# A change to a kernel

A Trainium2 kernel in Tile for eight cores. Each change is traced through the code before it is run; then its result is given, and at the end why.

## The inputs

From the reference program:

~~~python
kernel_name = 'mk_conv_attn_hybrid_d2_conv_nchw512_r2_86bd14'
~~~

The reference program's inputs, by name, type and shape, before any split over the cores:

~~~text
x: bfloat16 [4, 256, 32, 32]
L0_conv_norm_gamma: bfloat16 [256]
L0_conv_norm_beta: bfloat16 [256]
L0_conv_wq: bfloat16 [256, 256]
L0_conv_bq: bfloat16 [256]
L0_conv_wk: bfloat16 [256, 256]
L0_conv_bk: bfloat16 [256]
L0_conv_wv: bfloat16 [256, 256]
L0_conv_bv: bfloat16 [256]
L0_conv_wp: bfloat16 [256, 256]
L0_conv_bp: bfloat16 [256]
L1_attn_q_w: bfloat16 [256, 256]
L1_attn_k_w: bfloat16 [256, 256]
L1_attn_v_w: bfloat16 [256, 256]
L1_attn_o_w: bfloat16 [256, 256]
L1_attn_gate_w: bfloat16 [512, 256]
L1_attn_up_w: bfloat16 [512, 256]
L1_attn_down_w: bfloat16 [256, 512]
L1_attn_norm1_w: bfloat16 [256]
L1_attn_norm2_w: bfloat16 [256]
L1_ffn_gate_w: bfloat16 [8, 256]
L1_ffn_w1: bfloat16 [8, 1024, 256]
L1_ffn_b1: bfloat16 [8, 1024]
L1_ffn_w2: bfloat16 [8, 256, 1024]
L1_ffn_b2: bfloat16 [8, 256]
~~~

## The kernel

This version passes the check below. Parts that the changes do not touch are left out, as marked.

~~~python
import numpy as np
import concourse.bass as bass
import concourse.tile as tile
from concourse import mybir
from concourse.libnrt import (
    TRN2_NUM_CORES_PER_NODE as NODE,
    PhysicalAddress,
    get_dma_mask_from_physical,
    logical_to_physical_core_id,
)
F32 = mybir.dt.float32
F16 = mybir.dt.float16
BF16 = mybir.dt.bfloat16
I32 = mybir.dt.int32
NTL = 15
NOV = NTL - 8
U32 = mybir.dt.uint32
ALU = mybir.AluOpType
ACTF = mybir.ActivationFunctionType
AX = mybir.AxisListType
P = 128
MX = 1.0 - 1e-5
EPS32 = 1.1920928955078125e-07
QK_MAX = 1.05
EK_MIN = 0.8
def input_shard_spec():
    return {
        "x": (("core_a", "core_b"), None, None, None),
        "L1_attn_q_w": (("core_a", "core_b", "hbm"), None),
# ... lines 30 to 38 left out
def kernel(tc, ins, outs):
# ... lines 40 to 42 left out
    from contextlib import ExitStack
    ident_np = np.eye(P, dtype=np.float32)
    grp_np = np.zeros((P, P), np.float32)
    for i in range(P):
        grp_np[i, (i // 8) * 8:(i // 8) * 8 + 8] = 1.0 / 8
    vis_np = np.zeros((2, P, 4), np.float32)
    for c in range(2):
        for s in range(4):
            vis_np[c, :, s] = (c + s) & 1
    ident_d = nc.inline_tensor(ident_np, name="ident_d")
    grp_d = nc.inline_tensor(grp_np, name="grp_d")
    vis_d = nc.inline_tensor(vis_np, name="vis_d")
    with ExitStack() as st:
        sb = st.enter_context(tc.sbuf_pool(name="sb", bufs=1))
        psctx = ExitStack()
        ps = psctx.enter_context(tc.psum_pool(name="ps", bufs=1))
        sactx = ExitStack()
        pool = {"cur": sactx.enter_context(tc.sbuf_pool(name="sbA", bufs=1))}
        KEEP = {"vis", "ident_f", "ident", "identb", "ones", "one8", "tri", "iota8", "iotaj", "iotas", "iotan", "dl", "thr", "tokid",
                "mhalf", "xm", "i8f", "wk_", "r4", "r4i", "b1T", "w_b2", "wmgT", "t1", "mv1", "every"}
        def T(shape, dt=F32, name=None, tag=None, bufs=None):
            kw = {}
            if bufs is not None:
                kw["bufs"] = bufs
            return (sb if name in KEEP else pool["cur"]).tile(shape, dt, name=name, tag=tag or name, **kw)
        def PA(shape, dt=F32, name="pa"):
            return ps.tile(shape, dt, name=name, tag="pa", bufs=2)
        def PB(shape, dt=F32, name="pb"):
            return ps.tile(shape, dt, name=name, tag="pb", bufs=2)
        def PW(shape, dt=F32, name="pw"):
            return ps.tile(shape, dt, name=name, tag="pw", bufs=2)
        def p2p(arm):
            first = arm.logical - arm.logical % 8
            me = arm.pa.phys
            def send(cl, dst, src, sem, to):
                there = logical_to_physical_core_id(first + to, arm.node_id_4, trn_type="TRN2")
                pa = PhysicalAddress.from_phys(there, node_id=arm.node_id_4)
                mask = get_dma_mask_from_physical(me, there)
                cl.remote_dma(dst, src, remote_sem=sem, pid=pa.pnc, routing_id=pa.rid, dma_engine_mask=mask)
                return bin(mask).count("1")
            return arm.logical % 8, send
        pid = nc.partition_id()
        c_idx = pid % 2
# ... lines 86 to 91 left out
        def load_col(name, eng):
            t = T([P, 2], BF16, "c_" + name)
            with nc.allow_non_contiguous_dma(reason="tiny"):
                eng.dma_start(out=t[:], in_=ins[name].rearrange("(r p) -> p r", p=P), allow_slow_non_contiguous=True)
            return t
        def load_row(name):
            t = T([1, 256], BF16, "r_" + name)
            nc.gpsimd.dma_start(out=t[:], in_=ins[name].rearrange("(a b) -> a b", a=1))
            return t
        def load_w(name, rows, cols, eng, src=None, tag=None):
            t = T([P, rows // P, cols], BF16, "w_" + name, tag=tag)
            s = ins[name] if src is None else src
            eng.dma_start(out=t[:], in_=s.rearrange("(r p) c -> p r c", p=P))
            return t
        grp = T([P, P], F32, "grp")
        nc.scalar.dma_start(out=grp[:], in_=grp_d[:, :])
        ident_f = T([P, P], F32, "ident_f")
        nc.scalar.dma_start(out=ident_f[:], in_=ident_d[:, :])
        gamma = load_col("L0_conv_norm_gamma", nc.scalar)
        beta = load_col("L0_conv_norm_beta", nc.scalar)
# ... lines 112 to 117 left out
        mhalf = T([P, 16], F32, "mhalf")
        nc.gpsimd.memset(mhalf[:], -0.5)
        bp_row = load_row("L0_conv_bp")
        vis = T([P, 4], F32, "vis")
# ... lines 122 to 138 left out
        b2_sb = T([8, 256], BF16, "w_b2")
# ... lines 140 to 170 left out
        for src, dst, eng in ((xsb, xo, nc.gpsimd), (hn, hno, nc.vector)):
# ... lines 172 to 175 left out
        identb = T([P, P], BF16, "identb")
        nc.vector.tensor_copy(identb[:], ident_f[:])
        ident = T([P, P], F16, "ident")
# ... lines 179 to 183 left out
        ones = T([P, P], F16, "ones")
        nc.vector.memset(ones[:], 1.0)
        one8 = T([P, 8], F32, "one8")
        nc.vector.memset(one8[:], 1.0)
        tri = T([P, P], F16, "tri")
# ... lines 189 to 191 left out
        iota8 = T([P, 8], F32, "iota8")
        nc.gpsimd.iota(iota8[:], pattern=[[1, 8]], base=0, channel_multiplier=0, allow_small_or_imprecise_dtypes=True)
        iotaj = T([P, NOV], F32, "iotaj")
        nc.gpsimd.iota(iotaj[:], pattern=[[1, NOV]], base=0, channel_multiplier=0, allow_small_or_imprecise_dtypes=True)
        iotan = T([P, P], F16, "iotan")
        nc.gpsimd.iota(iotan[:], pattern=[[1, P]], base=-1024, channel_multiplier=0, allow_small_or_imprecise_dtypes=True)
        iotas = T([P, NOV * P], F16, "iotas")
        nc.gpsimd.iota(iotas[:], pattern=[[1, NOV * P]], base=0, channel_multiplier=0, allow_small_or_imprecise_dtypes=True)
        thr = T([P, 4], F32, "thr")
        nc.gpsimd.iota(thr[:], pattern=[[P, 4]], base=0, channel_multiplier=0, allow_small_or_imprecise_dtypes=True)
        tokid = T([P, 4], F32, "tokid")
        nc.gpsimd.iota(tokid[:], pattern=[[P, 4]], base=0, channel_multiplier=1, allow_small_or_imprecise_dtypes=True)
        evac_flip = [0]
        evac_last = [None]
        def evac(dst, src):
            evac_flip[0] ^= 1
            if evac_flip[0]:
                evac_last[0] = nc.vector.tensor_copy(dst, src)
            else:
                evac_last[0] = nc.scalar.copy(dst, src)
        def transpose_w(src, R, C, dst, alloc=None):
            per = max(1, 8 // R)
            for c0 in range(0, C, per):
                n = min(per, C - c0)
                pt = (alloc or PW)([P, n, R * P], BF16, "ptw")
                for i in range(n):
                    for r in range(R):
                        nc.tensor.transpose(pt[:, i, r * P:(r + 1) * P], src[:, r, (c0 + i) * P:(c0 + i + 1) * P], identb[:])
                evac(dst[:, c0:c0 + n], pt[:])
        wpT = T([P, 2, 256], F16, "wpT")
        transpose_w(wp0, 2, 2, wpT, PB)
        WT = T([P, 2, 256], F16, "WT")
# ... lines 224 to 228 left out
        AT = T([P, 2, 256], F16, "AT")
# ... lines 230 to 255 left out
        wall = T([P, 8, 640], F16, "wall")
        with tc.collective(replica_groups=groups, shared_outs=[wall[:]], sems=1, stream="ws") as cc_:
            (recv,) = cc_.sems
            cc_.remote_dma_broadcast_einops(wall[:], wown[:], remote_sem=recv, repeat="R p f -> S p R f")
            cc_.wait_inc(recv, 16, acquire=[wall[:]])
        wat = [wall[:, :, d * P:(d + 1) * P].rearrange("p r (w c) -> p w r c", w=4) for d in range(2)]
        wgu = T([P, 2, 2, 512], F16, "wgu")
# ... lines 263 to 295 left out
        def conv_score(s):
            pS = conv_ps[s] = PA([P, 1024])
            for hf in range(2):
                for ck in range(2):
                    nc.tensor.matmul(pS[:, hf * 512:(hf + 1) * 512], qp[:, ck, s * P:(s + 1) * P], hn[:, ck, hf * 512:(hf + 1) * 512], start=(ck == 0), stop=(ck == 1))
        def conv_softmax(s):
            pS = conv_ps.pop(s)
            nm = T([P, 1], F32, "nm", bufs=2)
            nc.vector.tensor_reduce(nm[:], pS[:], AX.X, ALU.max, negate=True)
            pe_ = T([P, 1024], F16, "pexp", bufs=3)
            den = T([P, 1], F32, "den", bufs=4)
            nc.scalar.activation(pe_[:], pS[:], ACTF.Exp, bias=nm[:], accum_out=den[:])
            conv_sm[s] = pe_, den
        def conv_tr(s):
            pe_ = conv_sm[s][0]
            pT = PB([P, 8, P], F16, "pT")
            for j in range(8):
                nc.tensor.transpose(pT[:, j], pe_[:, j * P:(j + 1) * P], ident[:])
            pTs = T([P, 8, P], F16, "pTs", bufs=2)
            nc.vector.tensor_copy(pTs[:], pT[:])
            conv_tr_[s] = pTs
# ... lines 317 to 382 left out
        wmgT = T([P, 2, 8], F16, "wmgT")
# ... lines 384 to 436 left out
        KV = 1024 + 4 * 264
# ... lines 438 to 476 left out
        tc.add_manual_dep(op.ins, vlast.ins.name, mybir.DependencyInfo(mybir.DependencyClass.Sync, mybir.DependencyReason.DATA))
        tc.add_manual_dep(op.ins, klast.ins.name, mybir.DependencyInfo(mybir.DependencyClass.Sync, mybir.DependencyReason.DATA))
# ... lines 479 to 484 left out
        psctx = ExitStack()
        ps = psctx.enter_context(tc.psum_pool(name="psB", bufs=1, reuse_waits="tile"))
        def PC(shape, dt=F32, name="pc"):
            return ps.tile(shape, dt, name=name, tag="pc", bufs=4)
        ln = T([P, 4, 256], F32, "ln", tag="g7")
        for s in range(4):
            op = nc.vector.tensor_scalar(ln[:, s], t0[:, s], mvt[:, s, 0:1], rr[:, 0, s:s + 1], ALU.subtract, ALU.mult)
            tc.add_manual_dep(op.ins, vlast.ins.name, mybir.DependencyInfo(mybir.DependencyClass.NoSync, mybir.DependencyReason.DATA))
# ... lines 493 to 499 left out
        h2T = T([P, 2, 512], F16, "h2T", tag="chan", bufs=2)
        x1 = T([P, 4, 256], F32, "x1", tag="g1")
        y1 = T([P, 4, 256], F32, "y1", tag="g3")
# ... lines 503 to 506 left out
        def oproj_slot(s):
            bank = PC([P, 512], F32, "ob")
            p1 = bank[:, 0:128].bitcast(F16)
            po = bank[:, 128:384]
            p2 = bank[:, 384:512].bitcast(F16)
            for d in range(2):
                nc.tensor.transpose(p1[:, d * P:(d + 1) * P], att[:, s, d * P:(d + 1) * P], ident[:])
            nc.vector.tensor_copy(aT[:, :, s * P:(s + 1) * P], p1.rearrange("p (d t) -> p d t", d=2))
            for d in range(2):
                nc.tensor.matmul(po, aT[:, d, s * P:(s + 1) * P], wat[d][:, 3], start=(d == 0), stop=(d == 1), skip_group_check=True)
            nc.vector.tensor_add(x1[:, s], po, ln[:, s])
            jk = T([P, 512], F32, "junk", bufs=3)
            nc.scalar.activation(jk[:, :256], x1[:, s], ACTF.Square, accum_out=ss2[:, s:s + 1])
            nc.vector.tensor_scalar(r3[:, s:s + 1], ss2[:, s:s + 1], 1.0 / 256, EPS32, ALU.mult, ALU.add)
            nc.scalar.activation(r3[:, s:s + 1], r3[:, s:s + 1], ACTF.Ln)
            r3_exp.append(nc.scalar.activation(r3[:, s:s + 1], r3[:, s:s + 1], ACTF.Exp, scale=-0.5))
            nc.vector.scalar_tensor_tensor(h2[:, s], x1[:, s], r3[:, s:s + 1], w2b[:], ALU.mult, ALU.mult)
            nc.gpsimd.tensor_add(y1[:, s], x1[:, s], t0[:, s])
            for d in range(2):
                nc.tensor.transpose(p2[:, d * P:(d + 1) * P], h2[:, s, d * P:(d + 1) * P], ident[:])
            nc.vector.tensor_copy(h2T[:, :, s * P:(s + 1) * P], p2.rearrange("p (d t) -> p d t", d=2))
        def exact_attention():
            kvs2 = (kv_own, kv_oth)
            hmask = T([P, 4], F32, "hmask")
            nc.vector.memset(hmask[:], 0.0)
            for hh in range(4):
                nc.vector.memset(hmask[32 * hh:32 * hh + 32, hh:hh + 1], 1.0)
            lim = T([P, 2, 4], F32, "lim")
            nc.vector.tensor_copy(lim[:, 0], tokid[:])
            nc.vector.scalar_tensor_tensor(lim[:, 1], vis[:], float(P), thr[:], ALU.mult, ALU.add)
            nc.vector.tensor_scalar(lim[:, 1], lim[:, 1], -0.5, None, ALU.add)
            with tc.For_i(0, 2) as d:
                kd = T([P, 2, 512], F16, "kd", tag="hno")
                ksq = T([P, 2, 512], F32, "ksq", tag="vraw")
                vd = T([P, 2, 4, P], F16, "vd", tag="qp")
                for a, t in enumerate(kvs2):
                    nc.vector.tensor_copy(kd[:, a], t[:, bass.ds(d * 512, 512)])
                    v4 = t[:, 1024:].rearrange("p (s h d) -> p s h d", s=4, h=8)[:, :, bass.ds(d * 4, 4)]
                    rek = T([P, 4, 4], F32, "rek", bufs=2)
                    nc.vector.reciprocal(rek[:], v4[:, :, :, 32])
                    nc.vector.tensor_mul(vd[:, a].rearrange("p s (h d) -> p s h d", h=4), v4[:, :, :, 0:32], rek[:].unsqueeze(3).to_broadcast([P, 4, 4, 32]))
                nc.vector.tensor_mul(ksq[:], kd[:], kd[:])
                with tc.For_i(0, 4) as s:
                    qc = T([P, P], F16, "qc", tag="halfq")
                    nc.vector.tensor_copy(qc[:], qT[:].rearrange("p d t -> p (d t)")[:, bass.ds(d * 512 + s * P, P)])
                    msk = T([P, 2, 512], F32, "msk", tag="w_L1_ffn_w2")
                    for a in range(2):
                        nc.vector.tensor_scalar(msk[:, a], iotas[:, 0:512], lim[:, a, bass.ds(s, 1)], -1e30, ALU.is_gt, ALU.mult)
                    with tc.For_i(0, 4) as hh:
                        qh = T([P, P], F16, "qh")
                        nc.vector.tensor_scalar(qh[:], qc[:], hmask[:, bass.ds(hh, 1)], None, ALU.mult)
                        half = T([P, P], F32, "halfneg")
                        nc.vector.tensor_scalar(half[:], hmask[:, bass.ds(hh, 1)].to_broadcast([P, P]), -0.5, None, ALU.mult)
                        vh = T([P, 2, 4, 32], F16, "vh")
                        for a in range(2):
                            nc.vector.tensor_copy(vh[:, a], vd[:, a, :, bass.ds(hh * 32, 32)])
                        pS = PA([P, 2, 512])
                        for a in range(2):
                            nc.tensor.matmul(pS[:, a], qh[:], kd[:, a], start=True, stop=False, skip_group_check=True)
                            nc.tensor.matmul(pS[:, a], half[:], ksq[:, a], start=False, stop=True, skip_group_check=True)
                        Sx = T([P, 2, 512], F32, "Sx", tag="qkraw")
                        nc.vector.tensor_add(Sx[:], pS[:], msk[:])
                        nmx = T([P, 1], F32, "nmx", bufs=2)
                        nc.vector.tensor_reduce(nmx[:], Sx[:], AX.XY, ALU.max, negate=True)
                        nc.vector.tensor_scalar(nmx[:], nmx[:], esc, None, ALU.mult)
                        ex = T([P, 2, 512], F16, "ex", tag="pexp", bufs=3)
                        dn = T([P, 1], F32, "dn", bufs=2)
                        nc.scalar.activation(ex[:], Sx[:], ACTF.Exp, scale=esc, bias=nmx[:], accum_out=dn[:])
                        pT = PC([P, 2, 4, P], F16, "pTx")
                        for a in range(2):
                            for sk in range(4):
                                nc.tensor.transpose(pT[:, a, sk], ex[:, a, sk * P:(sk + 1) * P], ident[:])
                        eT = T([P, 2, 4, P], F16, "eT", tag="pTs", bufs=2)
                        nc.vector.tensor_copy(eT[:], pT[:])
                        po = PC([P, 32], F32, "pox")
                        for a in range(2):
                            for sk in range(4):
                                nc.tensor.matmul(po[:], eT[:, a, sk], vh[:, a, sk], start=(a == 0 and sk == 0), stop=(a == 1 and sk == 3))
                        nc.vector.reciprocal(dn[:], dn[:])
                        nc.vector.tensor_scalar(att[:].rearrange("p a b -> p (a b)")[:, bass.ds(s * 256 + d * P + hh * 32, 32)], po[:], dn[:], None, ALU.mult)
        units = []
        for srci in range(2):
            for sk in range(4):
                for hl in ((0, 1), (2, 3), (4, 5), (6, 7)) if sk < 2 else ((0, 4, 1, 5), (2, 6, 3, 7)):
                    units.append((srci, sk, hl))
        kvs = (kv_own, kv_oth)
        scores = {}
        def score(u):
# ... lines 595 to 597 left out
            kT = kvs[srci][:, 0:1024].rearrange("p (d t) -> p d t", d=2)
            pS = PA([P, nh, 1024 // nh])
            half = nh // 2
            for i in range(half):
                for k in (i, i + half):
                    hd = hl[k]
                    d, hh = hd // 4, hd % 4
                    nc.tensor.matmul(pS[:, k, 0:n], kT[32 * hh:32 * hh + 32, d, sk * P:(sk + 1) * P], qT[32 * hh:32 * hh + 32, d, sk * P:512], start=True, stop=True, skip_group_check=True)
            scores[u] = pS
        safe = T([P, 40], F16, "safe")
        qk2 = T([P, 4, 2], F32, "qk2")
        op = nc.gpsimd.tensor_mul(qk2[:], g[:], g[:])
        tc.add_manual_dep(op.ins, vlast_pool.ins.name, mybir.DependencyInfo(mybir.DependencyClass.NoSync, mybir.DependencyReason.DATA))
        nc.gpsimd.tensor_mul(qk2[:], qk2[:], ss[:])
        nc.gpsimd.tensor_scalar(safe[:, 0:8], qk2[:].rearrange("p a b -> p (a b)"), QK_MAX, None, ALU.is_le)
        nc.gpsimd.tensor_scalar(safe[:, 8:40], kv_oth[:, 1024:].rearrange("p (s d) -> p s d", d=33)[:, :, 32], EK_MIN, None, ALU.is_ge)
        nsafe = T([P, 1], F32, "nsafe")
        unsafe = T([P, 1], I32, "unsafe")
        score(0)
        score(1)
        for u, (srci, sk, hl) in enumerate(units):
            n = (4 - sk) * P
            nh = len(hl)
            vv = kvs[srci][:, 1024:].rearrange("p (s h d) -> p s h d", s=4, h=8)
            pS = scores.pop(u)
            pe2 = T([P, nh, 1024 // nh], F16, "pe2", bufs=4)
            nc.scalar.activation(pe2[:, :, 0:n], pS[:, :, 0:n], ACTF.Exp, scale=esc)
            if u + 2 < len(units):
                score(u + 2)
            if srci == 0:
                nc.vector.tensor_mul(pe2[:, :, 0:P], pe2[:, :, 0:P], trim[:].unsqueeze(1).to_broadcast([P, nh, P]))
            else:
                nc.vector.tensor_scalar(pe2[:, :, 0:P], pe2[:, :, 0:P], vis[:, sk:sk + 1], None, ALU.mult)
            for s in list(range(sk + 1, 4)) + [sk]:
                for i, hd in enumerate(hl):
                    last = srci == 1 and sk == s and hd == 7
                    nc.tensor.matmul(acc[s][:, hd], pe2[:, i, (s - sk) * P:(s - sk + 1) * P], vv[:, sk, hd], start=first[s], stop=last, skip_group_check=True)
                    first[s] = False
            if srci == 1 and hl[-1] == 7:
                if sk == 0:
                    nc.tensor.matmul(accs[0][:, 264:304], ones[:], safe[:], start=False, stop=True, skip_group_check=True)
                    nc.vector.tensor_reduce(nsafe[:], accs[0][:, 264:304], AX.X, ALU.add)
                    nc.vector.tensor_scalar(unsafe[:], nsafe[:], 40.0 * P - 0.5, None, ALU.is_lt)
                nc.vector.reciprocal(rd[:, sk], acc[sk][:, :, 32])
                nc.vector.tensor_mul(att[:, sk].rearrange("p (h d) -> p h d", h=8), acc[sk][:, :, 0:32], rd[:, sk].unsqueeze(2).to_broadcast([P, 8, 32]))
                oproj_slot(sk)
        viol = nc.values_load(unsafe[0:1, 0:1], engines=[mybir.EngineType.PE, mybir.EngineType.Activation, mybir.EngineType.DVE, mybir.EngineType.Pool, mybir.EngineType.SP], min_val=0, max_val=1)
        with tc.If(viol > 0, preferred_fallthrough_block=False, name="rowmax"):
            exact_attention()
            for s in range(4):
                oproj_slot(s)
        pre = nc.scalar.preload_act_table_set("silu_and_others")
        tc.add_manual_dep(pre.ins, r3_exp[-1].ins.name, mybir.DependencyInfo(mybir.DependencyClass.NoSync, mybir.DependencyReason.DATA))
        act = T([P, 4, 512], F16, "act", tag="g2")
        for f in range(4):
            pgu = PA([P, 2, 512])
            for i in range(2):
                for d in range(2):
                    nc.tensor.matmul(pgu[:, i], wgu[:, i, d, f * P:(f + 1) * P], h2T[:, d], start=(d == 0), stop=(d == 1))
            sg = T([P, 512], F32, "sg", tag="junk", bufs=3)
            silu = nc.scalar.activation(sg[:], pgu[:, 0], ACTF.Silu)
            nc.vector.tensor_mul(act[:, f], sg[:], pgu[:, 1])
        pre = nc.scalar.preload_act_table_set("natural_log_exp_and_others")
        tc.add_manual_dep(pre.ins, silu.ins.name, mybir.DependencyInfo(mybir.DependencyClass.NoSync, mybir.DependencyReason.DATA))
        t1 = T([P, 4, 256], F32, "t1")
        mv1 = T([P, 4, 2], F32, "mv1")
        r4 = T([P, 4], F32, "r4")
        r4i = T([P, 4], F32, "r4i")
        nmr4 = T([P, 4], F32, "nmr4")
        xm = T([P, 4, 256], F16, "xm")
        for s in range(4):
            pd = PC([P, 256])
            for f in range(4):
                nc.tensor.matmul(pd[:], act[:, f, s * P:(s + 1) * P], wall[:, :, 512 + 32 * f:544 + 32 * f], start=(f == 0), stop=(f == 3))
            nc.vector.tensor_add(t1[:, s], pd[:], y1[:, s])
            st6 = T([P, 6], F32, "st6", bufs=2)
            nc.vector.bn_stats(st6[:], t1[:, s])
            nc.vector.bn_aggr(mv1[:, s], st6[:])
            nc.vector.tensor_scalar(r4i[:, s:s + 1], mv1[:, s, 1:2], 1e-5, None, ALU.add)
            nc.scalar.activation(r4[:, s:s + 1], r4i[:, s:s + 1], ACTF.Ln)
            nc.scalar.activation(r4[:, s:s + 1], r4[:, s:s + 1], ACTF.Exp, scale=-0.5)
            nc.vector.scalar_tensor_tensor(nmr4[:, s:s + 1], mv1[:, s, 0:1], -1.0, r4[:, s:s + 1], ALU.mult, ALU.mult)
            nc.scalar.activation(xm[:, s], t1[:, s], ACTF.Identity, bias=nmr4[:, s:s + 1], scale=r4[:, s:s + 1])
        def to_chan(src, name):
            dst = T([P, 2, 512], F16, name, tag="chan", bufs=2)
            for d in range(2):
                pt = PC([P, 512], F16, "ptc")
                for s in range(4):
                    nc.tensor.transpose(pt[:, s * P:(s + 1) * P], src[:, s, d * P:(d + 1) * P], ident[:])
                evac(dst[:, d], pt[:])
            return dst
        xmT = to_chan(xm, "xmT")
        lg = T([P, 4, 8], F32, "lg")
        plg = PC([P, 4, 8])
        for s in range(4):
            for d in range(2):
                nc.tensor.matmul(plg[:, s], xmT[:, d, s * P:(s + 1) * P], wmgT[:, d], start=(d == 0), stop=(d == 1))
        nc.vector.tensor_copy(lg[:], plg[:])
        m8 = T([P, 4, 8], F32, "m8")
        i8 = T([P, 4, 8], U32, "i8")
        for s in range(4):
            nc.vector.max(m8[:, s], lg[:, s])
            nc.vector.max_index(i8[:, s], m8[:, s], lg[:, s])
        i8f = T([P, 4, 2], F32, "i8f")
        nc.vector.tensor_copy(i8f[:], i8[:, :, 0:2])
        dl = T([P, 4], F32, "dl")
        psctx.close()
        ps = st.enter_context(tc.psum_pool(name="ps2", bufs=1, reuse_waits="tile"))
        sactx.close()
        pool["cur"] = st.enter_context(tc.sbuf_pool(name="sbM", bufs=1, reuse_waits="tile"))
        o_nat = T([P, 8, 2, 512], BF16, "o_nat")
        nc.gpsimd.memset(o_nat[:].rearrange("p a b c -> p (a b c)").bitcast(F32), 0.0)
        def PB(shape, dt=F32, name="pb"):
            return ps.tile(shape, dt, name=name, tag="pb", bufs=3)
        oh = T([P, 4, 2, 8], F32, "oh")
        sel = T([P, 4, 8], F16, "sel")
        nc.vector.tensor_tensor(oh[:], iota8[:].unsqueeze(1).unsqueeze(1).to_broadcast([P, 4, 2, 8]), i8f[:].unsqueeze(3).to_broadcast([P, 4, 2, 8]), ALU.is_equal)
        nc.vector.tensor_add(sel[:], oh[:, :, 0], oh[:, :, 1])
        prk = PB([P, 5, 8])
        for t in range(4):
            nc.tensor.matmul(prk[:, t], tri[:], sel[:, t], start=True, stop=(t == 0), skip_group_check=True)
            for t2 in range(t):
                nc.tensor.matmul(prk[:, t], ones[:], sel[:, t2], start=False, stop=(t2 == t - 1), skip_group_check=True)
        for t in range(4):
            nc.tensor.matmul(prk[:, 4], ones[:], sel[:, t], start=(t == 0), stop=(t == 3), skip_group_check=True)
        nc.vector.tensor_sub(dl[:], m8[:, :, 0], m8[:, :, 1])
        eop = nc.scalar.activation(dl[:], dl[:], ACTF.Exp, scale=-1.0)
        pre = nc.scalar.preload_act_table_set("gelu_and_others")
        tc.add_manual_dep(pre.ins, eop.ins.name, mybir.DependencyInfo(mybir.DependencyClass.NoSync, mybir.DependencyReason.DATA))
        wk_ = T([P, 4, 2], F32, "wk_")
        dp = T([P, 4], F32, "dp")
        rkS = T([P, 4, 8], F32, "rkS")
        nc.vector.scalar_tensor_tensor(rkS[:], sel[:], -1024.0, prk[:, 0:4], ALU.mult, ALU.add)
        S = T([P, 4, NTL * P], F16, "S")
        CH = [(0, P), (P, P), (2 * P, 2 * P), (4 * P, 4 * P), (8 * P, 4 * P), (12 * P, 3 * P)]
        def build_S(ci, ts=range(4)):
            c0, n = CH[ci]
            for t in ts:
                if c0 < 8 * P:
                    for e in range(c0 // P, (c0 + n) // P):
                        nc.vector.tensor_scalar(S[:, t, e * P:(e + 1) * P], iotan[:], rkS[:, t, e:e + 1], None, ALU.is_equal)
                    continue
                o0 = c0 - 8 * P
                sb_ = T([P, 512], F16, "Sb", bufs=2)
                nc.vector.tensor_scalar(sb_[:, :n], iotas[:, o0:o0 + n], pos[:, t, 1:2], None, ALU.is_equal)
                nc.vector.tensor_scalar(S[:, t, c0:c0 + n], iotas[:, o0:o0 + n], pos[:, t, 0:1], None, ALU.is_equal)
                nc.vector.tensor_add(S[:, t, c0:c0 + n], S[:, t, c0:c0 + n], sb_[:, :n])
        build_S(0)
        R9 = T([P, 4, 9], F16, "R9")
        nc.vector.tensor_copy(R9[:, :, 0:1], tokid[:].unsqueeze(2))
        nc.vector.tensor_scalar(dp[:], dl[:], 1.0, None, ALU.add)
        nc.vector.reciprocal(wk_[:, :, 0], dp[:])
        nc.vector.tensor_mul(wk_[:, :, 1], dl[:], wk_[:, :, 0])
        tmpc = T([P, 4, 2, 8], F32, "tmpc")
        comb = T([P, 4, 8], F32, "comb")
        nc.vector.tensor_mul(tmpc[:], oh[:], wk_[:].unsqueeze(3).to_broadcast([P, 4, 2, 8]))
        nc.vector.tensor_add(comb[:], tmpc[:, :, 0], tmpc[:, :, 1])
        nc.vector.tensor_copy(R9[:, :, 1:9], comb[:])
        pos = T([P, 4, 2], F32, "pos")
        ohj = T([P, NOV, 8], F32, "ohj")
        eji = T([P, NOV], I32, "eji")
        ntot = T([P, 1], I32, "ntot")
        cnt = T([P, 5, 8], F32, "cnt")
        nc.vector.tensor_copy(cnt[:], prk[:])
        def overflow():
            cg = T([P, 8, 3], F32, "cg")
            nc.vector.tensor_tensor(cg[:], cnt[:, 4].unsqueeze(2).to_broadcast([P, 8, 3]), thr[:, 1:4].unsqueeze(1).to_broadcast([P, 8, 3]), ALU.is_gt)
            nt = T([P, 8], F32, "nt")
            nc.vector.tensor_reduce(nt[:], cg[:], AX.X, ALU.add)
            end = T([P, 8], F32, "end")
            nc.vector.tensor_tensor_scan(end[:], one8[:], nt[:], 0.0, ALU.mult, ALU.add)
            nc.vector.tensor_copy(ntot[:], end[:, 7:8])
            ij = iotaj[:].unsqueeze(2).to_broadcast([P, NOV, 8])
            le2 = T([P, NOV, 8], F32, "le2")
            nc.vector.tensor_tensor(le2[:], ij, end[:].unsqueeze(1).to_broadcast([P, NOV, 8]), ALU.is_ge)
            ej = T([P, NOV], F32, "ej")
            nc.vector.tensor_reduce(ej[:], le2[:], AX.X, ALU.add)
            nc.vector.tensor_scalar(eji[:], ej[:], 7.0, None, ALU.min)
            base = T([P, 8], F32, "base")
            nc.vector.tensor_sub(base[:], end[:], nt[:])
            none = T([P, 4, 8], F32, "none")
            nc.vector.tensor_scalar(none[:], cnt[:, 0:4], float(P) - 0.5, -4096.0, ALU.is_lt, ALU.mult)
            nc.vector.tensor_add(none[:], none[:], cnt[:, 0:4])
            z = T([P, 4, 8], F32, "z")
            nc.vector.tensor_scalar(base[:], base[:], -1.0, None, ALU.add)
            nc.vector.scalar_tensor_tensor(z[:], base[:].unsqueeze(1).to_broadcast([P, 4, 8]), float(P), none[:], ALU.mult, ALU.add)
            ohz = T([P, 4, 2, 8], F32, "ohz")
            nc.vector.tensor_mul(ohz[:], oh[:], z[:].unsqueeze(2).to_broadcast([P, 4, 2, 8]))
            nc.vector.tensor_reduce(pos[:], ohz[:], AX.X, ALU.add)
            nc.vector.tensor_scalar(base[:], base[:], 1.0, None, ALU.add)
            nc.vector.tensor_tensor(ohj[:], ij, base[:].unsqueeze(1).to_broadcast([P, NOV, 8]), ALU.is_ge)
            nc.vector.tensor_sub(ohj[:], ohj[:], le2[:])
        t1h = T([P, 4, 256], F16, "t1h", tag="tok16", bufs=2)
        nc.scalar.copy(t1h[:], t1[:])
        combT = T([8, 4, P], F16, "combT")
        pct = ps.tile([8, 4, P], F32, name="pct", tag="pb", bufs=3)
        for s in range(4):
            nc.tensor.transpose(pct[:, s], comb[:, s], ident_f[:])
        nc.scalar.copy(combT[:], pct[:])
        oacc = [ps.tile([P, 512], F32, name="oacc%d" % d, tag="oacc%d" % d, bufs=1) for d in range(2)]
        for d in range(2):
            nc.tensor.matmul(oacc[d][:], b2_sb[:, d * P:(d + 1) * P], combT[:].rearrange("p s t -> p (s t)"), start=True, stop=False, skip_group_check=True)
            for s in range(4):
                nc.tensor.matmul(oacc[d][:, s * P:(s + 1) * P], t1h[:, s, d * P:(d + 1) * P], ident[:], start=False, stop=False, skip_group_check=True)
        b1g = T([P, NOV, 8], F32, "b1g")
        def build_b1(j):
            evp = nc.gpsimd.value_load(eji[0:1, j:j + 1], min_val=0, max_val=7)
            nc.gpsimd.tensor_copy(b1g[:, j], b1T[:, bass.ds(evp * 8, 8)])
        C = T([P, NTL, 512], F16, "C", tag="g6c")
        xs = {}
        def gather(ci):
            c0, n = CH[ci]
            px = [PB([P, 512], F32, "pxs") for _ in range(2)]
            xt = T([P, 2, 512], F16, "xst", bufs=3)
            for d in range(2):
                for t in range(4):
                    nc.tensor.matmul(px[d][:, :n], xm[:, t, d * P:(d + 1) * P], S[:, t, c0:c0 + n], start=(t == 0), stop=(t == 3))
                if ci == 0:
                    evac(xt[:, d, :n], px[d][:, :n])
                else:
                    nc.vector.tensor_copy(xt[:, d, :n], px[d][:, :n])
            nt_ = n // P
            pg = PB([P, 4, 9], F32, "pG")
            for i in range(nt_):
                for t in range(4):
                    nc.tensor.matmul(pg[:, i], S[:, t, c0 + i * P:c0 + (i + 1) * P], R9[:, t], start=(t == 0), stop=(t == 3), skip_group_check=True)
            j0 = c0 // P
            for i in range(nt_):
                xs[j0 + i] = (xt, i)
            return pg, nt_, j0
        def slots(pg, nt_, j0):
            G = T([P, 4, 9], F32, "G", bufs=2)
            nc.vector.tensor_copy(G[:, :nt_], pg[:, :nt_])
            if j0 >= 8:
                gm = T([P, 4, 8], F32, "gm", bufs=2)
                nc.vector.tensor_mul(gm[:, :nt_], G[:, :nt_, 1:9], ohj[:, j0 - 8:j0 - 8 + nt_])
                ws = T([P, 4], F32, "ws", bufs=2)
                nc.vector.tensor_reduce(ws[:, :nt_], gm[:, :nt_], AX.X, ALU.add)
            for i in range(nt_):
                wcol = ws[:, i:i + 1] if j0 >= 8 else G[:, i, 1 + j0 + i:2 + j0 + i]
                nc.vector.tensor_scalar(C[:, j0 + i], iotas[:, 0:512], G[:, i, 0:1], wcol, ALU.is_equal, ALU.mult)
        def weights(j, ev, c0, n):
            if j < 8:
                return every[:, j, c0:c0 + n]
            return every[:, bass.ds(ev, 1), c0:c0 + n].rearrange("p a b -> p (a b)")
        def layer1(j):
            xt, i = xs[j]
            ev = nc.tensor.value_load(eji[0:1, j - 8:j - 7], min_val=0, max_val=7) if j >= 8 else None
            ga_ = T([P, 8, P], F16, "gact", bufs=3)
            for q in range(2):
                ph = ps.tile([P, 4, P], F32, name="ph", tag="ph", bufs=3)
                for k in range(4):
                    ht = q * 4 + k
                    for d in range(2):
                        nc.tensor.matmul(ph[:, k], weights(j, ev, d * 1024 + ht * P, P), xt[:, d, i * P:(i + 1) * P], start=(d == 0), stop=(d == 1), skip_group_check=True)
                for k in range(4):
                    ht = q * 4 + k
                    bias = b1T[:, j * 8 + ht:j * 8 + ht + 1] if j < 8 else b1g[:, j - 8, ht:ht + 1]
                    nc.scalar.activation(ga_[:, ht], ph[:, k], ACTF.Gelu, bias=bias)
            return ga_, ev
        def layer2(j, ga_, ev):
            py = ps.tile([P, 256], F32, name="py", tag="pb", bufs=3)
            for ht in range(8):
                nc.tensor.matmul(py[:], ga_[:, ht], weights(j, ev, 2048 + ht * 256, 256), start=(ht == 0), stop=(ht == 7))
            y = T([P, 256], F16, "y", bufs=2)
            nc.vector.tensor_copy(y[:], py[:])
            return y
        def combine(j, y):
            for d in range(2):
                nc.tensor.matmul(oacc[d][:], y[:, d * P:(d + 1) * P], C[:, j], start=False, stop=True, skip_group_check=True)
        NST = 12
        g0 = gather(0)
        build_S(1)
        pend = None
        for j in range(NST):
            cur = layer1(j)
            if j == 0:
                g1 = gather(1)
                slots(*g0)
                build_S(2)
                overflow()
                nreg = nc.values_load(ntot[0:1, 0:1], engines=[mybir.EngineType.PE, mybir.EngineType.Activation, mybir.EngineType.DVE], min_val=0, max_val=NOV)
                for k in range(NOV):
                    build_b1(k)
            if j == 1:
                g2 = gather(2)
                slots(*g1)
                build_S(3)
            if j == 2:
                slots(*g2)
                g3 = gather(3)
                slots(*g3)
                build_S(4)
            if j == 6:
                slots(*gather(4))
            if pend is not None:
                yy = layer2(j - 1, *pend)
                combine(j - 1, yy)
            pend = cur
        yy = layer2(NST - 1, *pend)
        combine(NST - 1, yy)
        def tail(j):
            if j == NTL:
                return
            with tc.If(nreg > j - 8, preferred_fallthrough_block=(j > NST), name="t%d" % j):
                if j == 12:
                    build_S(5)
                    slots(*gather(5))
                cur = layer1(j)
                yy = layer2(j, *cur)
                combine(j, yy)
                tail(j + 1)
        tail(NST)
        oT = T([P, 2, 512], BF16, "oT")
        for d in range(2):
            evac(oT[:, d], oacc[d][:])
        with tc.collective(replica_groups=groups, shared_outs=[o_nat[:]], sems=8, stream="out") as cl:
            for arm in tc.SwitchCoreId([mybir.EngineType.Pool], n=4 * NODE):
                rank, send = p2p(arm)
                send(cl, o_nat[:, rank].rearrange("p a b -> p (a b)"), oT[:].rearrange("p a b -> p (a b)"), cl.sems[rank], 0)
# ... lines 918 to 923 left out
        for R in range(8):
            b, c = R // 2, R % 2
            for cc in range(2):
                src = o_nat[:, R, cc].rearrange("p (k r t) -> p k r t", k=2, r=2)
                dst = o_seq[:, b, cc].rearrange("p (k u) t -> p k u t", k=2)
                dst = dst[:, :, 1:3] if c else dst[:, :, 0:4:3]
                if cc == 0 or c:
                    nc.vector.tensor_copy(dst, src)
                else:
                    nc.scalar.copy(dst, src)
            if c:
                ov = out[b].rearrange("(cc p) h w -> p cc (h w)", p=P)
                (nc.scalar if b % 2 else nc.sync).dma_start(out=ov, in_=o_seq[:, b].rearrange("p cc a t -> p cc (a t)"))
~~~

## The check

Each version is built for the chip and then run in the instruction-level simulator with its race detector on. The run must end, and the outputs must be finite and agree with the reference within bounds. A version can fail by a data race, a semaphore race, a deadlock, NaN or inf, wrong values, a read of memory that it has not written, or a refusal by the build. The simulator fills memory that was never written with NaN and refuses most reads of bytes that still belong to an earlier tile. Tile gives a tile its slot at its first write; tiles of one tag take their slots in the order in which the code first writes them, while other ready work may be reordered; a deadlock over slots is found when the kernel is built. The race detector takes semaphore waits and drains, with what follows from them, as order. Queue order serves between TensorE's matmuls and transposes, except in the row-tile case below; on another engine it does not order a compute instruction's write after an earlier compute instruction's read, whatever the distance. It also counts as data races, when nothing orders them, two engines on one PSUM bank and 32-partition quadrant, reads included; two matmuls from different row tiles of one tiling mode into one bank and quadrant; and two Pool instructions in which different Q7 cores both read or both write the same 16 partitions, the cores being counted from each operand's start partition. A wait on an engine's compute instruction covers its earlier compute instructions. Most reads of SBUF or PSUM bytes last written under another tensor's name are refused, padding included.

## Change 1, to the kernel above

~~~diff
--- before.py
+++ after.py
@@ -58,7 +58,7 @@
         ps = psctx.enter_context(tc.psum_pool(name="ps", bufs=1))
         sactx = ExitStack()
         pool = {"cur": sactx.enter_context(tc.sbuf_pool(name="sbA", bufs=1))}
-        KEEP = {"vis", "ident_f", "ident", "identb", "ones", "one8", "tri", "iota8", "iotaj", "iotas", "iotan", "dl", "thr", "tokid",
+        KEEP = {"vis", "ident_f", "ident", "identb", "ones", "one8", "tri", "iota8", "iotaj", "iotas", "iotan", "dl", "t1h", "thr", "tokid",
                 "mhalf", "xm", "i8f", "wk_", "r4", "r4i", "b1T", "w_b2", "wmgT", "t1", "mv1", "every"}
         def T(shape, dt=F32, name=None, tag=None, bufs=None):
             kw = {}
@@ -641,22 +641,34 @@
                 nc.vector.reciprocal(rd[:, sk], acc[sk][:, :, 32])
                 nc.vector.tensor_mul(att[:, sk].rearrange("p (h d) -> p h d", h=8), acc[sk][:, :, 0:32], rd[:, sk].unsqueeze(2).to_broadcast([P, 8, 32]))
                 oproj_slot(sk)
+        gus = {}
+        def gate_up(hf, f):
+            for i in range(2):
+                for d in range(2):
+                    nc.tensor.matmul(gus[hf, f][:, i], wgu[:, i, d, f * P:(f + 1) * P], h2T[:, d, hf * 256:(hf + 1) * 256], start=(d == 0), stop=(d == 1), skip_group_check=True)
+        for f in range(0, 4, 2):
+            two = PA([P, 2, 2, 256], F32, "gu0")
+            gus[0, f], gus[0, f + 1] = two[:, 0], two[:, 1]
+            gate_up(0, f)
+            gate_up(0, f + 1)
         viol = nc.values_load(unsafe[0:1, 0:1], engines=[mybir.EngineType.PE, mybir.EngineType.Activation, mybir.EngineType.DVE, mybir.EngineType.Pool, mybir.EngineType.SP], min_val=0, max_val=1)
         with tc.If(viol > 0, preferred_fallthrough_block=False, name="rowmax"):
             exact_attention()
             for s in range(4):
                 oproj_slot(s)
+            for f in range(4):
+                gate_up(0, f)
         pre = nc.scalar.preload_act_table_set("silu_and_others")
         tc.add_manual_dep(pre.ins, r3_exp[-1].ins.name, mybir.DependencyInfo(mybir.DependencyClass.NoSync, mybir.DependencyReason.DATA))
         act = T([P, 4, 512], F16, "act", tag="g2")
         for f in range(4):
-            pgu = PA([P, 2, 512])
-            for i in range(2):
-                for d in range(2):
-                    nc.tensor.matmul(pgu[:, i], wgu[:, i, d, f * P:(f + 1) * P], h2T[:, d], start=(d == 0), stop=(d == 1))
-            sg = T([P, 512], F32, "sg", tag="junk", bufs=3)
-            silu = nc.scalar.activation(sg[:], pgu[:, 0], ACTF.Silu)
-            nc.vector.tensor_mul(act[:, f], sg[:], pgu[:, 1])
+            gus[1, f] = PC([P, 2, 256], F32, "gu1")
+            gate_up(1, f)
+        for hf in range(2):
+            for f in range(4):
+                sg = T([P, 256], F32, "sg", tag="junkq", bufs=2)
+                silu = nc.scalar.activation(sg[:], gus[hf, f][:, 0], ACTF.Silu)
+                nc.vector.tensor_mul(act[:, f, hf * 256:(hf + 1) * 256], sg[:], gus[hf, f][:, 1])
         pre = nc.scalar.preload_act_table_set("natural_log_exp_and_others")
         tc.add_manual_dep(pre.ins, silu.ins.name, mybir.DependencyInfo(mybir.DependencyClass.NoSync, mybir.DependencyReason.DATA))
         t1 = T([P, 4, 256], F32, "t1")
@@ -665,37 +677,40 @@
         r4i = T([P, 4], F32, "r4i")
         nmr4 = T([P, 4], F32, "nmr4")
         xm = T([P, 4, 256], F16, "xm")
+        t1h = T([P, 4, 256], F16, "t1h")
+        lg = T([P, 4, 8], F32, "lg")
+        m8 = T([P, 4, 8], F32, "m8")
+        i8 = T([P, 4, 8], U32, "i8")
+        xmT = T([P, 2, 512], F16, "xmT", tag="chan", bufs=2)
+        pds = []
+        for k in range(2):
+            two = PA([P, 2, 512], F32, "pd")
+            pds += [two[:, 0, 0:256], two[:, 1, 0:256]]
         for s in range(4):
-            pd = PC([P, 256])
             for f in range(4):
-                nc.tensor.matmul(pd[:], act[:, f, s * P:(s + 1) * P], wall[:, :, 512 + 32 * f:544 + 32 * f], start=(f == 0), stop=(f == 3))
-            nc.vector.tensor_add(t1[:, s], pd[:], y1[:, s])
+                nc.tensor.matmul(pds[s], act[:, f, s * P:(s + 1) * P], wall[:, :, 512 + 32 * f:544 + 32 * f], start=(f == 0), stop=(f == 3))
+            nc.vector.tensor_add(t1[:, s], pds[s], y1[:, s])
             st6 = T([P, 6], F32, "st6", bufs=2)
             nc.vector.bn_stats(st6[:], t1[:, s])
             nc.vector.bn_aggr(mv1[:, s], st6[:])
             nc.vector.tensor_scalar(r4i[:, s:s + 1], mv1[:, s, 1:2], 1e-5, None, ALU.add)
             nc.scalar.activation(r4[:, s:s + 1], r4i[:, s:s + 1], ACTF.Ln)
             nc.scalar.activation(r4[:, s:s + 1], r4[:, s:s + 1], ACTF.Exp, scale=-0.5)
-            nc.vector.scalar_tensor_tensor(nmr4[:, s:s + 1], mv1[:, s, 0:1], -1.0, r4[:, s:s + 1], ALU.mult, ALU.mult)
-            nc.scalar.activation(xm[:, s], t1[:, s], ACTF.Identity, bias=nmr4[:, s:s + 1], scale=r4[:, s:s + 1])
-        def to_chan(src, name):
-            dst = T([P, 2, 512], F16, name, tag="chan", bufs=2)
-            for d in range(2):
-                pt = PC([P, 512], F16, "ptc")
-                for s in range(4):
-                    nc.tensor.transpose(pt[:, s * P:(s + 1) * P], src[:, s, d * P:(d + 1) * P], ident[:])
-                evac(dst[:, d], pt[:])
-            return dst
-        xmT = to_chan(xm, "xmT")
-        lg = T([P, 4, 8], F32, "lg")
-        plg = PC([P, 4, 8])
-        for s in range(4):
-            for d in range(2):
-                nc.tensor.matmul(plg[:, s], xmT[:, d, s * P:(s + 1) * P], wmgT[:, d], start=(d == 0), stop=(d == 1))
-        nc.vector.tensor_copy(lg[:], plg[:])
-        m8 = T([P, 4, 8], F32, "m8")
-        i8 = T([P, 4, 8], U32, "i8")
-        for s in range(4):
+            if s % 2:
+                nc.vector.tensor_scalar(xm[:, s], t1[:, s], mv1[:, s, 0:1], r4[:, s:s + 1], ALU.subtract, ALU.mult)
+            else:
+                nc.vector.scalar_tensor_tensor(nmr4[:, s:s + 1], mv1[:, s, 0:1], -1.0, r4[:, s:s + 1], ALU.mult, ALU.mult)
+                nc.scalar.activation(xm[:, s], t1[:, s], ACTF.Identity, bias=nmr4[:, s:s + 1], scale=r4[:, s:s + 1])
+            nc.gpsimd.tensor_copy(t1h[:, s], t1[:, s])
+            bank = PC([P, 512], F32, "ptl")
+            pt = bank[:, 0:P].bitcast(F16).rearrange("p (d t) -> p d t", d=2)
+            plg = bank[:, P:P + 8]
+            for d in range(2):
+                nc.tensor.transpose(pt[:, d], xm[:, s, d * P:(d + 1) * P], ident[:])
+            evac(xmT[:, :, s * P:(s + 1) * P], pt)
+            for d in range(2):
+                nc.tensor.matmul(plg, xmT[:, d, s * P:(s + 1) * P], wmgT[:, d], start=(d == 0), stop=(d == 1), skip_group_check=True)
+            nc.vector.tensor_copy(lg[:, s], plg)
             nc.vector.max(m8[:, s], lg[:, s])
             nc.vector.max_index(i8[:, s], m8[:, s], lg[:, s])
         i8f = T([P, 4, 2], F32, "i8f")
@@ -787,18 +802,18 @@
             nc.vector.tensor_scalar(base[:], base[:], 1.0, None, ALU.add)
             nc.vector.tensor_tensor(ohj[:], ij, base[:].unsqueeze(1).to_broadcast([P, NOV, 8]), ALU.is_ge)
             nc.vector.tensor_sub(ohj[:], ohj[:], le2[:])
-        t1h = T([P, 4, 256], F16, "t1h", tag="tok16", bufs=2)
-        nc.scalar.copy(t1h[:], t1[:])
-        combT = T([8, 4, P], F16, "combT")
-        pct = ps.tile([8, 4, P], F32, name="pct", tag="pb", bufs=3)
-        for s in range(4):
-            nc.tensor.transpose(pct[:, s], comb[:, s], ident_f[:])
-        nc.scalar.copy(combT[:], pct[:])
         oacc = [ps.tile([P, 512], F32, name="oacc%d" % d, tag="oacc%d" % d, bufs=1) for d in range(2)]
         for d in range(2):
-            nc.tensor.matmul(oacc[d][:], b2_sb[:, d * P:(d + 1) * P], combT[:].rearrange("p s t -> p (s t)"), start=True, stop=False, skip_group_check=True)
             for s in range(4):
-                nc.tensor.matmul(oacc[d][:, s * P:(s + 1) * P], t1h[:, s, d * P:(d + 1) * P], ident[:], start=False, stop=False, skip_group_check=True)
+                nc.tensor.matmul(oacc[d][:, s * P:(s + 1) * P], t1h[:, s, d * P:(d + 1) * P], ident[:], start=True, stop=False, skip_group_check=True)
+        def bias2():
+            combT = T([8, 4, P], F16, "combT")
+            pct = ps.tile([8, 4, P], F32, name="pct", tag="pb", bufs=3)
+            for s in range(4):
+                nc.tensor.transpose(pct[:, s], comb[:, s], ident_f[:])
+            nc.vector.tensor_copy(combT[:], pct[:])
+            for d in range(2):
+                nc.tensor.matmul(oacc[d][:], b2_sb[:, d * P:(d + 1) * P], combT[:].rearrange("p s t -> p (s t)"), start=False, stop=False, skip_group_check=True)
         b1g = T([P, NOV, 8], F32, "b1g")
         def build_b1(j):
             evp = nc.gpsimd.value_load(eji[0:1, j:j + 1], min_val=0, max_val=7)
@@ -876,7 +891,6 @@
                 slots(*g0)
                 build_S(2)
                 overflow()
-                nreg = nc.values_load(ntot[0:1, 0:1], engines=[mybir.EngineType.PE, mybir.EngineType.Activation, mybir.EngineType.DVE], min_val=0, max_val=NOV)
                 for k in range(NOV):
                     build_b1(k)
             if j == 1:
@@ -888,8 +902,11 @@
                 g3 = gather(3)
                 slots(*g3)
                 build_S(4)
+                bias2()
             if j == 6:
                 slots(*gather(4))
+            if j == 9:
+                nreg = nc.values_load(ntot[0:1, 0:1], engines=[mybir.EngineType.PE, mybir.EngineType.Activation, mybir.EngineType.DVE], min_val=0, max_val=NOV)
             if pend is not None:
                 yy = layer2(j - 1, *pend)
                 combine(j - 1, yy)
~~~

### Trace

1. The diff, hunk by hunk.
 - `KEEP` gains "t1h", so that tile moves to pool `sb`.
 - Gate/up is split into token halves. Half 0 goes to two `PA([P, 2, 2, 256], F32, "gu0")` tiles before `values_load(unsafe)`. The `rowmax` branch gains `gate_up(0, f)`. Half 1 goes to four `PC` tiles "gu1". `sg` moves to the tag `junkq`, bufs 2.
 - The down projection writes `pds` views of two `PA` tiles. `xm` for odd s is computed on Vector, and `t1h` is copied on Pool. The transposes and router logits share one `PC` bank "ptl" per s.
 - `oacc` now opens with the t1h matmuls, `start=True` for each s. The b2 term moves into `bias2()` with `start=False`.
 - `nreg` is loaded at j == 9 instead of j == 0, and `bias2()` is called at j == 2.

2. PSUM sizes. A `gu0` tile is 2*2*256*4 = 4096 bytes per partition, two banks. Tag `pa` has bufs=2, which is four banks. `PC` tiles are at most 2048 bytes, and four of them make four banks. The total is eight of eight banks, as before. `two[:, 0]` is [P, 2, 256], 2048 bytes, exactly one bank, so each matmul output of 256 fp32 stays inside a bank.

3. Written-bits inside a half tile. `gate_up(0, 0)` runs i=0: d=0 start, d=1 stop; then i=1: d=0 start. The second start clears the bits of the whole 2 KiB bank, but group i=0 is complete and nothing adds to it later. The data stay, so this closes.

4. Operands of the early half. `h2T[:, d, 0:256]` is written by `oproj_slot(0)` and `oproj_slot(1)`, both issued before `gate_up(0, f)`. `wgu` is an existing tile. If the branch runs, `h2T` is rewritten and `gate_up(0, f)` repeats with `start=True`. The values are right in either case.

5. Slots of `pa` over time. In the main attention loop `score(u)` takes a `PA` tile, and the `pe2` Exp is its last reader. After the last unit both slots become free.
 - f=0: the first `gu0` tile is first written by `gate_up(0, 0)` and takes one slot.
 - f=2: the second `gu0` tile takes the other slot.
 - Both slots are now occupied. Their last readers are `nc.scalar.activation(sg[:], gus[hf, f][:, 0], ACTF.Silu)` and `nc.vector.tensor_mul(act[:, f, ...], sg[:], gus[hf, f][:, 1])`, which stand after the `If`.

6. Does anything between those points want a `pa` slot? `exact_attention()` runs inside `tc.If(viol > 0, ...)` and contains `pS = PA([P, 2, 512])`, first written by `nc.tensor.matmul(pS[:, a], qh[:], kd[:, a], start=True, ...)`. `PA` is `ps.tile(shape, dt, name=name, tag="pa", bufs=2)`, and `ps` at that moment is pool `psB`, the same pool that served `gu0`. So `pS` is the third live tile of a two-slot tag.

7. Can a `gu0` slot be released before `pS` is written? A tile is released after all its accessors. The accessors of both `gu0` tiles include `gate_up(0, f)` for f = 0..3 inside the same branch, placed after `exact_attention()` and the second round of `oproj_slot`. They also include the Silu and the multiply after the `If`.
 - The in-branch `gate_up` reads `h2T`, which the in-branch `oproj_slot` writes from `att`, which `exact_attention` writes from the scores in `pS`.
 - The branch is scheduled as one unit and the Silu after it reads what the in-branch `gate_up` writes, so it cannot move ahead of it.
 - Hence `pS` waits for a release that waits for instructions depending on `pS`. This is a closed cycle.

8. Could reordering let `pS` go first? Tiles of one tag are first written in code order. `gu0` is first written before the `If`, and its early writes are outside the branch. Even if `pS` came earlier, the order of tags forbids it. Whether `viol` is 0 at run time does not matter, since the branch is built in any case and the slot allocation covers it. In the old code `pgu = PA(...)` was allocated after the `If`, so `pS` found free slots. The left-out lines of `score` (595 to 597) do not alter this count, since its printed `PA` and the later `gu0` are visible. The cycle stands.

9. Remaining slots. `gu1` takes four `pc` slots after the branch, and Silu plus multiply release each of them. "ptl" then follows. The `pd` tiles follow `gu0` on `pa` after its release. Neither of these adds a cycle.

10. The router tail. In `bank`, `pt` covers fp32 columns 0..127 as [P, 2, 128] F16, and `plg` covers columns 128..135. The `plg` matmul reads `xmT`, which `evac` writes after reading `pt`, so the read of the bank comes before that write. `t1h` is copied by Pool from SBUF to SBUF, which is legal. The Vector form for odd s computes (t1 - mean)*r4, the same value as the bias form.

11. `oacc`. For one d: s=0 starts columns 0..127, s=1 starts 128..255, s=2 starts 256..383, s=3 starts 384..511, all in one 2 KiB bank. The Trainium skill (PSUM) states that a `first_mm` matmul clears the bits of the entire bank for the quadrants it writes. After s=3 only columns 384..511 have set bits. The first later matmul is `combine(0, y)` at j=1 with `start=False`. It overwrites columns 0..383, so the t1 residual of tokens 0..383 is lost. The old code had a single `start=True` over all 512 columns. This is a second fault, giving finite wrong values if the kernel ran.

12. `nreg` at j == 9 precedes `tail(NST)`, its only user, and `ntot` is written in `overflow()` at j == 0. `bias2()` at j == 2 reads `comb`, written long before, and takes one of three `pb` slots, which its own copy releases. Both close.

13. Ranking. The `pa` slot cycle is met while the kernel is being built, independent of the data and of the schedule. The `oacc` fault would appear only in a run that compares values. The forecast is therefore a deadlock over slots: `pS` of `exact_attention` waits on the `gu0` tiles that are still needed after it.

Verdict before the run: it deadlocks (chance of passing: 3 in 100).

### Result

The version deadlocked.

~~~text
concourse.bass_interp.DeadlockException: Deadlock detected!
Tile pa_1768 (needed by I-1708, BassTileLoopBlock from kernel.py::538) is waiting for a slot of tag 'pa' (without tag= or offset=, a tile's tag is its name) of pool 'psB' (bufs=2); all of that tag's slots are held by gu0_1665, gu0_1674.
If the tiles on a line above must be live at the same time, raise bufs= for their tag or give some of them another tag.
Core 0, ins I-1804, InstMatmult from kernel.py::513 deadlocked waiting for instruction I-1802, InstTensorScalarPtr from kernel.py::586 to complete in instruction I-1804
Core 0, ins I-1804, InstMatmult from kernel.py::513 deadlocked waiting for instruction I-1793, InstMatmult from kernel.py::584 to start in instruction I-1804
Core 0, ins I-1805, InstMatmult from kernel.py::513 deadlocked waiting for instruction I-1802, InstTensorScalarPtr from kernel.py::586 to complete in instruction I-1805
Core 0, ins I-1805, InstMatmult from kernel.py::513 deadlocked waiting for instruction I-1804, InstMatmult from kernel.py::513 to start in instruction I-1805
Core 0, ins I-1805, InstMatmult from kernel.py::513 deadlocked waiting for instruction I-1793, InstMatmult from kernel.py::584 to start in instruction I-1805
Core 0, ins I-1806, InstTensorCopy from kernel.py::514 deadlocked waiting for instruction I-1804, InstMatmult from kernel.py::513 to complete in instruction I-1806
Core 0, ins I-1806, InstTensorCopy from kernel.py::514 deadlocked waiting for instruction I-1805, InstMatmult from kernel.py::513 to complete in instruction I-1806
Core 0, ins I-1806, InstTensorCopy from kernel.py::514 deadlocked waiting for instruction I-1793, InstMatmult from kernel.py::584 to start in instruction I-1806
Core 0, ins I-1807, InstMatmult from kernel.py::516 deadlocked waiting for instruction I-1806, InstTensorCopy from kernel.py::514 to complete in instruction I-1807
Core 0, ins I-1807, InstMatmult from kernel.py::516 deadlocked waiting for instructio
~~~

## Trying a fix

Steps 6 and 7 found it: `pa_1768` is `pS` of `exact_attention`, needed by the loop block I-1708 while `gu0_1665` and `gu0_1674` hold both `pa` slots. The scores can borrow a `gu0` tile, which the branch refills. Step 11's `oacc` fault is mended too.

~~~diff
--- before.py
+++ after.py
@@ -526,5 +526,5 @@
                 nc.tensor.transpose(p2[:, d * P:(d + 1) * P], h2[:, s, d * P:(d + 1) * P], ident[:])
             nc.vector.tensor_copy(h2T[:, :, s * P:(s + 1) * P], p2.rearrange("p (d t) -> p d t", d=2))
-        def exact_attention():
+        def exact_attention(pS):
             kvs2 = (kv_own, kv_oth)
             hmask = T([P, 4], F32, "hmask")
@@ -561,10 +561,9 @@
                         for a in range(2):
                             nc.vector.tensor_copy(vh[:, a], vd[:, a, :, bass.ds(hh * 32, 32)])
-                        pS = PA([P, 2, 512])
                         for a in range(2):
                             nc.tensor.matmul(pS[:, a], qh[:], kd[:, a], start=True, stop=False, skip_group_check=True)
                             nc.tensor.matmul(pS[:, a], half[:], ksq[:, a], start=False, stop=True, skip_group_check=True)
                         Sx = T([P, 2, 512], F32, "Sx", tag="qkraw")
-                        nc.vector.tensor_add(Sx[:], pS[:], msk[:])
+                        nc.vector.tensor_add(Sx[:], pS, msk[:])
                         nmx = T([P, 1], F32, "nmx", bufs=2)
                         nc.vector.tensor_reduce(nmx[:], Sx[:], AX.XY, ALU.max, negate=True)
@@ -654,5 +653,5 @@
         viol = nc.values_load(unsafe[0:1, 0:1], engines=[mybir.EngineType.PE, mybir.EngineType.Activation, mybir.EngineType.DVE, mybir.EngineType.Pool, mybir.EngineType.SP], min_val=0, max_val=1)
         with tc.If(viol > 0, preferred_fallthrough_block=False, name="rowmax"):
-            exact_attention()
+            exact_attention(two[:].rearrange("p a b c -> p a (b c)"))
             for s in range(4):
                 oproj_slot(s)
@@ -806,5 +805,5 @@
         for d in range(2):
             for s in range(4):
-                nc.tensor.matmul(oacc[d][:, s * P:(s + 1) * P], t1h[:, s, d * P:(d + 1) * P], ident[:], start=True, stop=False, skip_group_check=True)
+                nc.tensor.matmul(oacc[d][:, s * P:(s + 1) * P], t1h[:, s, d * P:(d + 1) * P], ident[:], start=(s == 0), stop=False, skip_group_check=True)
         def bias2():
             combT = T([8, 4, P], F16, "combT")
~~~

The branch now asks for no third `pa` tile. Its scores fill the second `gu0` tile as two whole banks, and `gate_up` overwrites them with `start=True` before the Silu. `oacc` clears its bits once per bank, as `acc` does. PSUM stays at eight banks. The risks left are the SBUF total, which gains 2 KiB for `t1h` in `sb`, and an outer PSUM tile used inside three nested loops. Chance of passing: 82 in 100.

The patched version passed the check.

The run confirms that the build completes without a third `pa` tile. The patch cures the fault and keeps the early half. It ties `exact_attention` to a `gu0` tile that `gate_up` must refill. No result shows whether the branch ran, no run tested `start=(s == 0)` alone, and nothing ran on a chip. `m8`, not in `KEEP`, is still read after `sactx.close()`, as before the change.

## Why change 1 failed

The deciding rule is Tile's: a tag has as many slots as its `bufs`, and a slot is released only after all accessors of its tile, those after the branch included. The branch is built and ordered whatever `viol` will be. In the kernel before change 1, `pgu = PA([P, 2, 512])` came after the branch, so no tile held a `pa` slot across it.

On a chip. The build stops while the instructions are being ordered, so no program exists and nothing reaches a chip.

The trace in hindsight. Step 7 decided it, on the count of two slots and three live tiles from steps 2, 5 and 6, which recounts correctly.

Step 11 found a second fault, and its order holds: `combine(0, y)` stands in the trip j=1, and `bias2()` is called only at j == 2. The lost bits in columns 0 to 383 hold too. The patched version uses `start=(s == 0)`. The effect of the fault was not run, since the build stopped first.

Step 8 set the left-out lines of `score` aside without resting on them.

To carry over. When a tile, in PSUM or in SBUF, is first written ahead of a conditional block and still read after it, count the live tiles of its tag against `bufs` inside the block, including tiles taken by functions the block calls.
